# A change to a kernel

A Trainium2 kernel in raw Bass. Each change is traced through the code before it is run; then its result is given, and at the end why.

## The inputs

From the reference program:

~~~python
kernel_name = 'mk_gnn_resnorm_d2_gnn_r8_799a5f'
~~~

The reference program's inputs, by name, type and shape:

~~~text
x: float32 [6250, 48]
src: int32 [200000]
dst: int32 [200000]
edge_attr_40: float32 [200000, 40]
edge_weight: float32 [200000]
node_type_119: int32 [6250]
node_vec: float32 [6250]
L0_gnn_Wq: float32 [4, 48, 48]
L0_gnn_gq: float32 [4, 48]
L0_gnn_bq: float32 [4, 48]
L0_gnn_Wk: float32 [4, 48, 48]
L0_gnn_gk: float32 [4, 48]
L0_gnn_bk: float32 [4, 48]
L0_gnn_Wm: float32 [4, 48, 48]
L0_gnn_Wu: float32 [4, 96, 48]
L0_gnn_go: float32 [4, 48]
L0_gnn_bo: float32 [4, 48]
L0_gnn_F1W: float32 [40, 48]
L0_gnn_F1b: float32 [48]
L0_gnn_F2W: float32 [48, 48]
L0_gnn_F2b: float32 [48]
L0_gnn_gn: float32 [48]
L0_gnn_bn: float32 [48]
L0_gnn_emb: float32 [119, 32]
L0_gnn_adapt: float32 [32, 32]
~~~

## The kernel

This version passes the check below. Parts that the changes do not touch are left out, as marked.

~~~python
from contextlib import ExitStack
import concourse.bass as bass
from concourse import mybir
F32 = mybir.dt.float32
I32 = mybir.dt.int32
BF16 = mybir.dt.bfloat16
ALU = mybir.AluOpType
ACT = mybir.ActivationFunctionType
AX = mybir.AxisListType.X
P = 128
N = 6250
E = 200000
H = 48
RBF = 40
L = 4
GF = 32
# ... lines 17 to 19 left out
T = 1568
S = P * T
TC = 28
PAIRS = T // TC // 2
WROW = 172
C_DST, C_SRC, C_MULT, C_HC, C_G = 40, 41, 43, 76, 124
DW = 81
ST = 50
# ... lines 28 to 30 left out
RQ = 4
# ... lines 32 to 37 left out
class Chain:
    def __init__(self, eng, sem, base=0):
        self.eng, self.sem, self.base, self.k = eng, sem, base, 0
    def link(self, ins):
        self.k += 1
        ins.then_inc(self.sem, 1)
        self.eng.wait_ge(self.sem, self.base + self.k)
    def last(self, per):
        assert self.k == per, (self.k, per)
def flat(ap):
    return ap.rearrange("p a b -> p (a b)")
def build(nc, a):
    root = ExitStack()
    with root:
        def sb(name, shape, dt=F32, ctx=root):
            return ctx.enter_context(nc.sbuf_tensor(name, shape, dt))
        def sem(name, ctx=root):
            return ctx.enter_context(nc.semaphore(name))
# ... lines 56 to 58 left out
                def _(pool):
                    for s in sems:
                        nc.gpsimd.sem_clear(s)
        def two(name, ctx=root):
            return [sem(f"{name}{h}", ctx) for h in range(2)]
        psum = root.enter_context(nc.psum_tensor("banks", [P, 8 * 512], F32))
        bank = [psum[:, i * 512:(i + 1) * 512] for i in range(8)]
        wide = nc.dram_tensor("edge_rows_by_src", (S, WROW), F32, kind="Internal").ap()
        ea_s = nc.dram_tensor("edge_attr_by_src", (S, RBF), F32, kind="Internal").ap()
        dst_s = nc.dram_tensor("dst_by_src", (S, 1), I32, kind="Internal").ap()
        bydst = nc.dram_tensor("edges_by_dst", (S, 2), I32, kind="Internal").ap()
        fill = nc.dram_tensor("fill_rows", (S + NN, H), F32, kind="Internal").ap()
        filld = nc.dram_tensor("dst_fill_rows", (S + NN, DW), F32, kind="Internal").ap()
        state = nc.dram_tensor("state_rows", (S + P + 1, ST), F32, kind="Internal").ap()
# ... lines 73 to 80 left out
        before = sb("before", [P, P])
        after = sb("after", [P, P])
# ... lines 83 to 90 left out
        const_chain = sem("const_chain")
        iota_done = sem("iota_done")
# ... lines 93 to 97 left out
            def _(pool):
                nc.gpsimd.iota(iota_i[:, :], [[1, P]], base=0, channel_multiplier=0).then_inc(iota_done, 1)
                nc.gpsimd.iota(pidx_i[:, :], [[0, 1]], base=0, channel_multiplier=1).then_inc(iota_done, 1)
            @block.vector
            def _(dve):
                c = Chain(dve, const_chain)
                c.link(nc.vector.memset(zero_b[:, :], 0.0))
                c.link(nc.vector.memset(minus_b[:, :], -1.0))
                c.link(nc.vector.memset(ones[:, :], 1.0))
                dve.wait_ge(iota_done, 2)
                c.link(nc.vector.tensor_copy(iota_f[:, :], iota_i[:, :]))
                c.link(nc.vector.tensor_copy(pidx[:, :], pidx_i[:, :]))
                c.link(nc.vector.tensor_copy(iota_b[:, :], iota_f[:, :]))
                for out, op in ((ident, ALU.is_equal), (ident_b, ALU.is_equal), (before, ALU.is_lt),
                                (after, ALU.is_gt)):
                    c.link(nc.vector.tensor_scalar(out[:, :], iota_f[:, :], pidx[:, 0:1], None, op))
                c.link(nc.vector.tensor_single_scalar(not_after[:, :], after[:, :], -1.0, ALU.add))
# ... lines 115 to 127 left out
        def counts():
# ... lines 129 to 132 left out
            with ExitStack() as sems_ctx, ExitStack() as clear_ctx, ExitStack() as ctx:
                def s_(name, shape, dt=F32):
                    return sb(f"{name}_cn", shape, dt, ctx)
                used = []
                def m_(name):
                    used.append(sem(f"{name}_cn", sems_ctx))
# ... lines 139 to 173 left out
                chain, wchain, sine = m_("chain"), m_("wchain"), m_("sine")
                zeroed, zero_d, zero_s = m_("zeroed"), m_("zero_d"), m_("zero_s")
                emb_ps, emb_sb, ee_dma, ee_rows = m_("emb_ps"), m_("emb_sb"), m_("ee_dma"), sem("ee_rows")
# ... lines 177 to 180 left out
                paired, pairs_out, filled, first_got = m_("paired"), m_("pairs_out"), sem("filled"), sem("first_got")
# ... lines 182 to 200 left out
                def _(sp):
# ... lines 202 to 217 left out
                    with sp.Fori(0, T // TC) as i:
                        sp.dma_start(filld_v[:, bass.ds(i * (TC * DW), TC * DW)], zeros[:, :]).then_inc(zero_d, 16)
                    fill_v = fill[0:S, :].rearrange("(p t) f -> p (t f)", p=P)
# ... lines 221 to 269 left out
                def _(pe):
                    def hold():
# ... lines 272 to 340 left out
                def _(act):
                    act.wait_ge(emb_sb, 2)
                    act.dma_start(elems, ee[0:NELEM, :]).then_inc(ee_dma, 16)
                    for key in range(2):
# ... lines 345 to 358 left out
                        if key == 0:
# ... lines 360 to 364 left out
                            nc.scalar.copy(pairs[:, :, 1], dst_i[:, :]).then_inc(paired, 1)
                @block.vector
                def _(dve):
# ... lines 368 to 424 left out
                    nc.vector.tensor_copy(embT[:, 0:NELEM], misc_ps[0:GF, 0:NELEM]).then_inc(emb_sb, 1)
                    dve.wait_ge(emb_ps, 2)
                    nc.vector.tensor_copy(ee[0:NELEM, GF:2 * GF], misc_ps[0:NELEM, 128:128 + GF]).then_inc(emb_sb, 1)
# ... lines 428 to 433 left out
                    nc.vector.tensor_copy(drow[:, :, 1 + GF:DW], x_n[:, :, :]).then_inc(rows_built, 1)
# ... lines 435 to 451 left out
                    nc.vector.tensor_reduce(falls[:, :], w_key[:, :], AX, ALU.add).then_inc(falls_ok, 1)
# ... lines 453 to 462 left out
        def gather_by_dst(mm_):
            with ExitStack() as ctx:
# ... lines 465 to 467 left out
                hold = mm_("gather_hold")[0]
# ... lines 469 to 471 left out
                def _(dve):
                    for h in range(2):
                        nc.vector.sem_inc(put[h], 16)
                    with dve.Fori(0, PAIRS) as i:
                        for h in range(2):
                            dve.wait_ge(put[h], 16 * i + 16)
                            nc.vector.tensor_copy(ix[h][:, :], dst_i[:, bass.ds((2 * i + h) * TC, TC)]
                                                  ).then_inc(want[h], 1)
                @block.gpsimd
                def _(pool):
                    with pool.Fori(0, PAIRS) as i:
                        for h in range(2):
                            pool.wait_ge(want[h], i + 1)
                            nc.gpsimd.sem_inc(hold, 1)
                            for t in range(TC):
                                nc.gpsimd.indirect_dma_start(
                                    out=gx[h][:, t * DW:(t + 1) * DW], out_offset=None, in_=dnodes,
                                    in_offset=bass.IndirectOffsetOnAxis(ap=ix[h][:, t:t + 1], axis=0)
                                ).then_inc(got[h], 16)
                @block.sync
                def _(sp):
                    with sp.Fori(0, PAIRS) as i:
                        for h in range(2):
                            sp.wait_ge(got[h], 16 * TC * i + 16 * TC)
                            sp.dma_start(filld_v[:, bass.ds((2 * i + h) * TC * DW, TC * DW)], gx[h][:, :]
                                         ).then_inc(put[h], 16)
                    for h in range(2):
                        sp.wait_ge(put[h], 16 * PAIRS + 16)
                @block.scalar
                def _(act):
                    act.wait_ge(put[0], 16 * PAIRS + 16)
                @block.tensor
                def _(pe):
                    pe.wait_ge(put[0], 16 * PAIRS + 16)
        def sort_by_dst(m_, mm_):
            with ExitStack() as ctx:
# ... lines 508 to 519 left out
                prod = s_("prod", [P, RT, NB])
# ... lines 521 to 530 left out
                sent = [sem(f"sent_d{q}") for q in range(RQ)]
# ... lines 532 to 549 left out
                def _(sp):
                    krow = a["dst_rows"]
                    def load(i, q):
                        k = RQ * i + q
                        sp.dma_start(keyrow[q % 2][:, :],
                                     krow[:, bass.ds(k * (RT * P), RT * P)].broadcast_to([P, RT * P])
                                     ).then_inc(key_dma[q % 2], 16)
# ... lines 557 to 570 left out
                def _(act):
                    with act.Fori(0, RLOOPS) as i:
                        for q in range(RQ):
                            h, n = q % 2, (RQ // 2) * i + q // 2 + 1
                            c0 = (RQ * i + q) * RT
                            act.wait_ge(turned[h], n)
                            nc.scalar.copy(lo1T[h][:, :], bank_bf(turn_ps[h])).then_inc(turned_sb[h], 1)
                            act.wait_ge(rows_free[q], i + 1)
                            nc.scalar.copy(rows[q][:, :, 0], src_i[:, bass.ds(c0, RT)])
                            nc.scalar.copy(rows[q][:, :, 1], dst_i[:, bass.ds(c0, RT)]).then_inc(payload[q], 1)
                @block.gpsimd
                def _(pool):
                    with pool.Fori(0, RLOOPS) as i:
                        for q in range(RQ):
                            pool.wait_ge(pos_ok[q], i + 1)
                            pool.wait_ge(payload[q], i + 1)
                            nc.gpsimd.sem_inc(go, 1)
                            for j in range(RT):
                                nc.gpsimd.indirect_dma_start(
                                    out=bydst,
                                    out_offset=bass.IndirectOffsetOnAxis(ap=pos[q][:, j:j + 1], axis=0),
                                    in_=rows[q][:, j, :], in_offset=None).then_inc(sent[q], 16)
# ... lines 593 to 615 left out
                def _(dve):
# ... lines 617 to 630 left out
                    per = RQ * (1 + (RT - 1) + 3)
# ... lines 632 to 662 left out
        def place():
            with ExitStack() as sems_ctx, ExitStack() as clear_ctx, ExitStack() as ctx:
                def s_(name, shape, dt=F32):
                    return sb(f"{name}_pl", shape, dt, ctx)
                used = []
                def m_(name):
                    used.append(sem(f"{name}_pl", sems_ctx))
# ... lines 670 to 678 left out
                prod = s_("prod", [P, RT, NB])
# ... lines 680 to 683 left out
                ea = [s_(f"ea_{h}", [P, RT * RBF]) for h in range(2)]
# ... lines 685 to 702 left out
                sent = [sem(f"sent_s{q}") for q in range(RQ)]
                go, pe_go, chain = m_("go"), m_("pe_go"), m_("chain")
# ... lines 705 to 710 left out
                ea_v = a["edge_attr"].rearrange("(p t) f -> p (t f)", p=P)
# ... lines 712 to 722 left out
                def _(sp):
                    def load(i, q):
                        k, h = RQ * i + q, q % 2
                        sp.dma_start(new_d[h][:, :, :], filld_v[:, bass.ds(k * (RT * DW), RT * DW)]
                                     ).then_inc(new_in[h], 16)
                        sp.dma_start(ea[h][:, :], ea_v[:, bass.ds(k * (RT * RBF), RT * RBF)]).then_inc(ea_in[h], 16)
                    sp.wait_ge(zero_w, 2)
                    for o in range(2):
                        sp.dma_start(f1w[o * RBF:(o + 1) * RBF, o * H:(o + 1) * H], a["f1w"]).then_inc(w_in, 16)
# ... lines 732 to 767 left out
                def _(pe):
                    def hold():
# ... lines 770 to 826 left out
                def _(act):
                    act.wait_ge(prep, 6)
                    with act.Fori(0, RLOOPS) as i:
                        for q in range(RQ):
# ... lines 831 to 833 left out
                            row = rows[q]
# ... lines 835 to 841 left out
                            nc.scalar.copy(lo1T[:, :], turn_ps[:, :]).then_inc(lo1T_sb, 1)
                            act.wait_ge(eaT_ps, n)
                            nc.scalar.copy(eaT[:, :], eaT_b[0:2 * RBF, :]).then_inc(eaT_sb, 1)
# ... lines 845 to 861 left out
                def _(dve):
# ... lines 863 to 874 left out
                    per = RQ * 5
                    with dve.Fori(0, RLOOPS) as i:
                        c = Chain(dve, chain, per * i)
                        for q in range(RQ):
                            h, n = q % 2, RQ * i + q + 1
                            k = RQ * i + q
                            row = rows[q]
# ... lines 882 to 892 left out
                            nc.vector.tensor_copy(vcd[:, :], dsc[h][:, :, RT]).then_inc(c.sem, 1)
# ... lines 894 to 897 left out
                            nc.vector.tensor_tensor(
                                row[:, :, C_HC:C_G], dsc[h][:, 1 + GF:DW, 1:RT + 1].rearrange("p f t -> p t f"),
                                cm[h][:, :].unsqueeze(2).broadcast_to([P, RT, H]), ALU.mult).then_inc(hc_ok, 1)
# ... lines 901 to 911 left out
                            nc.vector.tensor_tensor(
                                row[:, :, C_G:WROW], gate_b[:, 0:RT * H].rearrange("p (t f) -> p t f", f=H),
                                row[:, :, C_HC:C_G], ALU.mult).then_inc(gate_used, 1)
                        c.last(per)
        counts()
        with ExitStack() as sems_ctx, ExitStack() as clear_ctx:
            used = []
            def m_(name):
                used.append(sem(f"{name}_un", sems_ctx))
# ... lines 921 to 929 left out
        passes(nc, a, root, sb, sem, cleared, two, psum, bank, (wide, ea_s, dst_s, bydst, fill, state, nodes, qnodes),
               (iota_f, pidx, ident, ones, count, first_i[0], last_i))
def pass_sems(two, sem):
# ... lines 933 to 935 left out
    for kind in ("layer", "nbr"):
        d["g_landed", kind] = two(f"g_landed_{kind}")
        d["chain", kind] = sem(f"pass_chain_{kind}")
    return d
def passes(nc, a, root, sb, sem, cleared, two, psum, bank, tabs, cst):
    wide, ea_s, dst_s, bydst, fill, state, nodes, qnodes = tabs
    iota_f, pidx, ident, ones, count, first_i, last_i = cst
    srcf = sb("srcf", [P, T])
    NT = T // TC
    same = sb("same", [P, NT, TC + 1])
    same_row = flat(same[:, :, :])
    def flags(k, zero=0):
        return same_row[:, bass.ds(k * (TC + 1) + 1 - zero, TC + zero)]
    ce_ps = psum[:, 0:(H + 1) * (TC + 1)].rearrange("p (f t) -> p f t", f=H + 1)
    es_ps = psum[:, 1424:1424 + TC]
    cq_ps = psum[:, 3 * 512:3 * 512 + H * (TC + 1)].rearrange("p (f t) -> p f t", f=H)
    cs_ps = [psum[:, b * 512:b * 512 + (H + 1) * (TC + 1)].rearrange("p (f t) -> p f t", f=H + 1) for b in (0, 3)]
    cf_ps = [psum[:, b * 512:b * 512 + H * (TC + 1)].rearrange("p (f t) -> p f t", f=H) for b in (0, 3)]
    logm = sb("logm", [P, T])
    hc = sb("hc", [P, NB, HC])
    GW = 2 * TC * 2 * H
    arena = sb("arena", [P, 2 * GW])
    g_all = arena[:, 0:GW].rearrange("p (a t f) -> p a t f", a=2, t=TC)
    pf_all = arena[:, GW:2 * GW].rearrange("p (a f) -> p a f", a=4)
# ... lines 960 to 962 left out
    ea = [sb(f"ea{h}", [P, TC, RBF]) for h in range(2)]
    di = [sb(f"di{h}", [P, TC], I32) for h in range(2)]
    er = [arena[:, 0:TC * WROW].rearrange("p (t f) -> p t f", t=TC), sb("er1", [P, TC, WROW])[:, :, :]]
    pair_i = [sb(f"pair_i{h}", [P, TC, 2], I32) for h in range(2)]
    qi = [sb(f"qi{h}", [P, H, TC + 1]) for h in range(2)]
    v = [sb(f"v{h}", [P, H + 1, TC + 1]) for h in range(2)]
    so = [sb(f"so{h}", [P, TC, ST]) for h in range(2)]
    sc = [sb(f"sc{h}", [P, TC]) for h in range(2)]
    mx = [sb(f"mx{h}", [P, TC + 1]) for h in range(2)]
    k1 = [sb(f"k1{h}", [P, TC + 1]) for h in range(2)]
# ... lines 973 to 975 left out
    qc = sb("qc", [P, H])
    vc = sb("vc", [P, H + 1])
    mc = sb("mc", [P, 1])
    kc = sb("kc", [P, 1])
    first_key = sb("first_key", [P, 1], I32)
# ... lines 981 to 985 left out
    fix_i = sb("fix_i", [P, 1], I32)
# ... lines 987 to 1004 left out
    gn = sb("gn", [P, 2, H])
    dis = sb("dis", [P, NB])
    PS = pass_sems(two, sem)
    setup_dma, setup_chain = sem("setup_dma"), sem("setup_chain")
    kc_ready, kc_dma, began = sem("kc_ready"), sem("kc_dma"), sem("began")
    go, pe_go = sem("pool_go"), sem("pe_go")
    def root_site(name):
        return sem(f"var_{name}"), sem(f"std_{name}")
    with ExitStack() as ctx:
        block = ctx.enter_context(nc.Block())
        wide_v = wide.rearrange("(p t) f -> p t f", p=P)
        @block.sync
        def _(sp):
            sp.dma_start(first_key[:, :], wide_v[:, 0, C_SRC:C_SRC + 1].bitcast(I32),
                         allow_slow_non_contiguous=True).then_inc(setup_dma, 16)
            sp.wait_ge(kc_ready, 1)
            sp.dma_start(kc[1:P, :], wide_v[0:P - 1, T - 1, C_SRC + 1:C_SRC + 2],
                         allow_slow_non_contiguous=True).then_inc(kc_dma, 16)
            sp.dma_start(hc[:, :, 0:H], a["x_nodes"]).then_inc(kc_dma, 16)
            sp.dma_start(gn[:, :, :], a["gnbn"].rearrange("(o a) f -> o a f", o=1).broadcast_to([P, 2, H])
                         ).then_inc(kc_dma, 16)
            sp.wait_ge(kc_dma, 48)
        @block.gpsimd
        def _(pool):
            pool.wait_ge(setup_dma, 16)
            nc.gpsimd.indirect_dma_start(
                out=qc[:, :], out_offset=None, in_=qnodes,
                in_offset=bass.IndirectOffsetOnAxis(ap=first_key[:, 0:1], axis=0)).then_inc(began, 16)
            pool.wait_ge(began, 16)
            nc.gpsimd.sem_inc(go, 1)
        @block.vector
        def _(dve):
            c = Chain(dve, setup_chain)
            c.link(nc.vector.memset(kc[:, :], -1.0))
            nc.vector.sem_inc(kc_ready, 1)
            for h in range(2):
                for name in ("rows_used", "g_used", "qi_ready", "prod_done", "so_ready"):
                    nc.vector.sem_inc(PS[name][h], 1)
            for h in range(2):
                c.link(nc.vector.memset(so[h][:, :, :], 0.0))
            c.link(nc.vector.memset(wu[:, :], 0.0))
            c.link(nc.vector.memset(hc[:, :, H:HC], 0.0))
            c.link(nc.vector.memset(same[:, :, 0], 0.0))
            for tile, value in ((vc, 0.0), (mc, 0.0), (prevf, -1.0)):
                c.link(nc.vector.memset(tile[:, :], value))
# ... lines 1050 to 1177 stand in the diff
        rows_v = (bydst if kind == "nbr" else ea_s).rearrange("(p t) f -> p t f", p=P)
        dst_v = dst_s.rearrange("(p t) o -> p (t o)", p=P)
        fill_v = fill[0:S, :].rearrange("(p t) f -> p (t f)", p=P)
        state_v = state[0:S, :].rearrange("(p t) f -> p t f", p=P)
        keyed = kind == "nbr"
        rbuf = pair_i if kind == "nbr" else ea
        def rows_in(n):
            return 32 * n if kind == "layer" else 16 * n + 16 * L * PAIRS
        with ExitStack() as ctx:
            block = ctx.enter_context(nc.Block())
            @block.sync
            def _(sp):
                with sp.Fori(0, PAIRS) as i:
                    for h in range(2):
                        n = done * PAIRS + i + 1
                        k = 2 * i + h
                        sp.wait_ge(m["rows_used"][h], n)
                        sp.dma_start(rbuf[h][:, :, :], rows_v[:, bass.ds(k * TC, TC), :]
                                     ).then_inc(m["row_landed"][h], 16)
                        if kind == "layer":
                            sp.dma_start(di[h][:, :], dst_v[:, bass.ds(k * TC, TC)]).then_inc(m["row_landed"][h], 16)
                            sp.wait_ge(m["qi_ready"][h], n)
                            sp.dma_start(pf_all[:, 2 + h, :], fill_v[:, bass.ds(k * (TC * H), TC * H)]
                                         ).then_inc(m["fill_landed"][h], 16)
            @block.gpsimd
            def _(pool):
                with pool.Fori(0, PAIRS) as i:
                    for h in range(2):
                        n = done * PAIRS + i + 1
                        pool.wait_ge(m["row_landed"][h], rows_in(n))
                        pool.wait_ge(m["g_used"][h], n)
                        nc.gpsimd.sem_inc(go, 1)
                        for t in range(TC):
                            if kind == "nbr":
                                idx, src, out = pair_i[h][:, t, 0:1], qnodes, g_all[:, h, t, 0:H]
                            else:
                                idx = di[h][:, t:t + 1]
                                src, out = nodes, g_all[:, h, t, :]
                            nc.gpsimd.indirect_dma_start(
                                out=out, out_offset=None, in_=src,
                                in_offset=bass.IndirectOffsetOnAxis(ap=idx, axis=0)
                            ).then_inc(m["g_landed", kind][h], 16)
            @block.scalar
            def _(act):
                def spread(i, h):
                    n = done * PAIRS + i + 1
# ... lines 1224 to 1226 left out
                    else:
                        act.wait_ge(m["prod_done"][h], n)
                        act.wait_ge(m["flags_ready"][h], i + 1)
                    nc.scalar.copy((cq_ps if kind == "layer" else cf_ps[h])[:, :, :],
                                   flags(k, 1).unsqueeze(1).broadcast_to([P, H, TC + 1])
                                   ).then_inc(m["cf_ready"][h], 1)
                    if kind == "nbr":
                        act.wait_ge(m["g_landed", kind][h], 16 * TC * (run * PAIRS + i + 1))
                        nc.scalar.copy(v[h][:, 0:H, 1:TC + 1], g_all[:, h, :, 0:H].rearrange("p t f -> p f t")
                                       ).then_inc(m["g_used"][h], 1)
                    else:
                        act.wait_ge(m["fill_landed"][h], 16 * n)
                        nc.scalar.copy(qi[h][:, :, 1:TC + 1],
                                       pf_all[:, 2 + h, :].rearrange("p (t f) -> p f t", f=H)
                                       ).then_inc(m["qi_ready"][h], 1)
                def exponentials(i, h):
                    act.wait_ge(m["s_ready"][h], run * PAIRS + i + 1)
                    nc.scalar.activation(es_ps, d2[h][:, :], ACT.Exp)
                    nc.scalar.activation(ce_ps[:, :, 1:TC + 1],
                                         d1[h][:, :].unsqueeze(1).broadcast_to([P, H + 1, TC]), ACT.Exp
                                         ).then_inc(m["coef_ready"][h], 1)
                def store(i, h):
                    n = done * PAIRS + i + 1
                    act.wait_ge(m["v_done"][h], n)
                    w = H if kind == "nbr" else H + 1
                    if kind == "layer":
                        nc.scalar.copy(so[h][:, :, H + 1], mx[h][:, 1:TC + 1])
                    nc.scalar.copy(so[h][:, :, 0:w].rearrange("p t f -> p f t"), v[h][:, 0:w, 1:TC + 1]
                                   ).then_inc(m["so_ready"][h], 1)
                    act.wait_ge(m["so_ready"][h], n + 1)
                    act.dma_start(state_v[:, bass.ds((2 * i + h) * TC, TC), :], so[h][:, :, :]
                                  ).then_inc(m["so_stored"][h], 16)
                def stored(i):
                    for h in range(2):
                        act.wait_ge(m["so_stored"][h], 16 * (done * PAIRS + i + 1))
                with act.Fori(0, PAIRS) as i:
                    for h in range(2):
                        spread(i, h)
                        if kind == "layer":
                            exponentials(i, h)
                        store(i, h)
                    stored(i)
            @block.vector
            def _(dve):
                per = {"layer": 31, "nbr": 4}[kind]
                with dve.Fori(0, PAIRS) as i:
                    c = Chain(dve, m["chain", kind], (run * PAIRS + i) * per)
                    for h in range(2):
                        n = done * PAIRS + i + 1
                        k = 2 * i + h
                        gh = g_all[:, h, :, :]
                        prod = pf_all[:, h, :].rearrange("p (t f) -> p t f", f=H)
                        dve.wait_ge(m["row_landed"][h], rows_in(n))
                        if keyed:
                            keys = pair_i[h][:, :, 1]
                            nc.vector.tensor_copy(srcf[:, bass.ds(k * TC, TC)], keys)
                            nc.vector.tensor_copy(k1[h][:, 0:1], kc[:, :])
                            c.link(nc.vector.tensor_copy(k1[h][:, 1:TC + 1], keys))
                            nc.vector.tensor_copy(kc[:, :], k1[h][:, TC:TC + 1])
                            nc.vector.tensor_tensor(flags(k), k1[h][:, 1:TC + 1],
                                                    k1[h][:, 0:TC], ALU.is_equal).then_inc(m["flags_ready"][h], 1)
                        if kind == "layer":
                            if h == 0:
                                c.link(nc.vector.memset(ce_ps[:, :, 0], 0.0))
                            dve.wait_ge(m["g_landed", kind][h], 16 * TC * (run * PAIRS + i + 1))
# ... lines 1292 to 1294 left out
                            dve.wait_ge(m["qi_ready"][h], n + 1)
                            dve.wait_ge(m["cf_ready"][h], n)
# ... lines 1297 to 1303 left out
                            nc.vector.tensor_reduce(sc[h][:, :], prod, AX, ALU.add).then_inc(m["prod_done"][h], 1)
# ... lines 1305 to 1309 left out
                            dve.wait_ge(m["so_ready"][h], n)
# ... lines 1311 to 1322 left out
                            dve.wait_ge(m["coef_ready"][h], run * PAIRS + i + 1)
# ... lines 1324 to 1329 left out
                        else:
                            dve.wait_ge(m["so_ready"][h], n)
                            dve.wait_ge(m["flags_ready"][h], i + 1)
                            dve.wait_ge(m["cf_ready"][h], n)
# ... lines 1334 to 1339 left out
                        nc.vector.tensor_tensor_scan(flat(v[h][:, 0:w, :]), flat(coef[:, 0:w, :]),
                                                     flat(v[h][:, 0:w, :]), 0.0, ALU.mult, ALU.add
                                                     ).then_inc(m["v_done"][h], 1)
                        dve.wait_ge(m["v_done"][h], n)
                        if keyed:
                            nc.vector.tensor_copy(vc[:, 0:w], v[h][:, 0:w, TC]).then_inc(m["prod_done"][h], 1)
# ... lines 1346 to 1349 left out
    def crossings(tag):
        with ExitStack() as ctx:
            chain, shifted, wanted, turned = (sem(f"{n}_{tag}") for n in
# ... lines 1353 to 1355 left out
            def _(sp):
                sp.wait_ge(wanted, 1)
                sp.dma_start(prevf[1:P, :], lastf[0:P - 1, :]).then_inc(shifted, 16)
                sp.wait_ge(shifted, 16)
            @block.tensor
            def _(pe):
                pe.wait_ge(wanted, 2)
                nc.tensor.matmul(bank[0][0:H + 1, 0:P], ones[:, 0:H + 1], diag[:, :], start=True, stop=True
                                 ).then_inc(turned, 1)
            @block.vector
            def _(dve):
                c = Chain(dve, chain)
                c.link(nc.vector.memset(mc[:, :], 0.0))
                nc.vector.tensor_copy(lastf[:, :], srcf[:, T - 1:T]).then_inc(wanted, 1)
# ... lines 1370 to 1389 left out
            if tag == "init":
                @block.scalar
                def _(act):
                    act.wait_ge(chain, 2)
                    nc.scalar.activation(logm[:, :], logm[:, :], ACT.Ln)
    GB = 7
    NG = NB // GB
    fin_chain, parts, ps_ok, ex = sem("fin_chain"), sem("parts"), sem("fin_ps"), sem("fin_exp")
    fixed, fix_sent = sem("fix_got"), sem("fix_sent")
    ns_got = [sem(f"ns_got{g}") for g in range(NG)]
# ... lines 1400 to 1463 left out
    ts = {n: sem(n) for n in T_SEMS}
    turn_chain = {k: sem(f"turn_chain_{k}") for k in ("init", "layer", "last")}
    w_dma, wq_dma, w_ok, w_sb = sem("w_dma"), sem("wq_dma"), sem("w_ok"), sem("w_sb")
    node_dma, q_dma, x_dma = sem("node_dma"), sem("q_dma"), sem("x_dma")
    fill_sent, qc_got = sem("fill_sent"), sem("qc_got")
# ... lines 1469 to 1491 left out
    def turnover(kind, l):
# ... lines 1493 to 1497 left out
        per = {"init": NG * 17 + 5, "layer": NG * 18 + 5, "last": NG * 22 + 4}[kind]
        def at(r, g):
            return r * NG + g + 1
        with ExitStack() as ctx:
            block = ctx.enter_context(nc.Block(no_gpsimd_drain=True))
# ... lines 1503 to 1556 left out
            def _(pe):
                def hold():
# ... lines 1559 to 1605 left out
            def _(act):
                fin_act(act, run)
                if has_z:
                    act.wait_ge(w_ok, l + 1)
                    nc.scalar.copy(wu[OFF:OFF + H, :], bank[7][OFF:OFF + H, 0:H]).then_inc(w_sb, 1)
# ... lines 1611 to 1652 left out
            def _(dve):
# ... lines 1654 to 1723 left out
                def rows_end(g):
                    if has_qk:
# ... lines 1726 to 1728 left out
                        for o in range(2):
                            x = rows144[:, g * GB:(g + 1) * GB, o * H:(o + 1) * H]
                            s_ = st_[:, :].rearrange("p (n o) -> p n o", o=2)[:, :, o]
                            nc.vector.tensor_tensor(x, x, s_.unsqueeze(2).broadcast_to([P, GB, H]), ALU.mult
                                                    ).then_inc(c.sem, 1)
                            c.k += 1
                        dve.wait_ge(c.sem, c.base + c.k)
# ... lines 1736 to 1771 left out
    end_chain, out_dma = sem("end_chain"), sem("out_dma")
    with ExitStack() as ctx:
        block = ctx.enter_context(nc.Block())
        run = L + 1
        @block.gpsimd
        def _(pool):
            fin_pool(run, 1)
        @block.tensor
        def _(pe):
            fin_pe(pe, run)
        @block.scalar
        def _(act):
            fin_act(act, run)
            for g in range(NG):
                act.wait_ge(ts["var_h"], run * NG + g + 1)
                nc.scalar.activation(stb[g % 2][:, :], stb[g % 2][:, :], ACT.Sqrt).then_inc(ts["std_h"], 1)
# ... lines 1788 to 1811 left out
        def _(sp):
            full = N // P
            for g in range(NG):
                sp.wait_ge(ts["row_ok"], run * NG + g + 1)
                n0, n1 = g * GB, min((g + 1) * GB, full)
                sp.dma_start(a["out"][n0 * P:n1 * P, :].rearrange("(n p) f -> p n f", p=P), xn[:, n0:n1, :]
                             ).then_inc(out_dma, 16)
            sp.dma_start(a["out"][full * P:N, :], xn[0:N - full * P, full, :]).then_inc(out_dma, 16)
            sp.wait_ge(out_dma, 16 * (NG + 1))
# ... lines 1821 to 1859 left out
~~~

## The check

Each version is built for the chip and then run in the instruction-level simulator with its race detector on. The run must end, and the outputs must be finite and agree with the reference within bounds. A version can fail by a data race, a semaphore race, a deadlock, NaN or inf, wrong values, a read of memory that it has not written, or a refusal by the build. The simulator fills memory that was never written with NaN and refuses most reads of bytes that still belong to an earlier tile.

## Change 1, to the kernel above

~~~diff
--- before.py
+++ after.py
@@ -1050,128 +1050,183 @@
     def init_pass():
         with ExitStack() as sems_ctx, ExitStack() as clear_ctx, ExitStack() as ctx:
             used = []
-            def two_(name):
-                used.extend(sem(f"{name}{h}_in", sems_ctx) for h in range(2))
-                return used[-2:]
+            def ring(name, k):
+                used.extend(sem(f"{name}{h}_in", sems_ctx) for h in range(k))
+                return used[-k:]
             clear_ctx.callback(cleared, used)
-            er_in, er_used, fill_in, qi_ready, cf_ready, flags_ready = (two_(n) for n in (
-                "er_in", "er_used", "fill_in", "qi_ready", "cf_ready", "flags_ready"))
-            sc_ok, v_done, so_ready, so_sent, ea_ready, ea_sent = (two_(n) for n in (
-                "sc_ok", "v_done", "so_ready", "so_sent", "ea_ready", "ea_sent"))
-            chain = two_("chain")[0]
+            er_in, er_used, ea_ready, ea_sent, flags_ready = (ring(n, 3) for n in (
+                "er_in", "er_used", "ea_ready", "ea_sent", "flags_ready"))
+            fill_in, qi_ready, sc_ok, t1_ok, cv_ready, v_done, so_ready, so_sent = (ring(n, 2) for n in (
+                "fill_in", "qi_ready", "sc_ok", "t1_ok", "cv_ready", "v_done", "so_ready", "so_sent"))
+            cq_ready, q_done, chain = (ring(n, 1)[0] for n in ("cq_ready", "q_done", "chain"))
+            er3 = [*er, sb("er2", [P, TC, WROW], F32, ctx)[:, :, :]]
+            ea3 = [*ea, sb("ea2", [P, TC, RBF], F32, ctx)]
+            di3 = [*di, sb("di2", [P, TC], I32, ctx)]
+            k13 = [*k1, sb("k12", [P, TC + 1], F32, ctx)]
+            CQW, CVW = GF * (TC + 1), (H + 1) * (TC + 1)
+            cq = psum[:, 0:CQW].rearrange("p (f t) -> p f t", f=GF)
+            cv = [psum[:, CQW + x * CVW:CQW + (x + 1) * CVW].rearrange("p (f t) -> p f t", f=H + 1) for x in range(2)]
             er_v = wide.rearrange("(p t) f -> p t f", p=P)
             fill_v = fill[0:S, :].rearrange("(p t) f -> p (t f)", p=P)
             state_v = state[0:S, :].rearrange("(p t) f -> p t f", p=P)
             ea_v = ea_s.rearrange("(p t) f -> p t f", p=P)
             dst_v = dst_s.rearrange("(p t) o -> p (t o)", p=P)
+            SIX = 6
+            LOOPS = (NT - 2) // SIX
+            assert SIX * LOOPS + 2 == NT
+            class Tile:
+                def __init__(self, i, j):
+                    self.k = SIX * i + j
+                    self.h, self.b = j % 2, j % 3
+                    self.n = (SIX // 2) * i + j // 2 + 1
+                    self.m = (SIX // 3) * i + j // 3 + 1
             block = ctx.enter_context(nc.Block())
             @block.sync
             def _(sp):
-                with sp.Fori(0, PAIRS) as i:
-                    for h in range(2):
-                        n, k = i + 1, 2 * i + h
-                        sp.wait_ge(er_used[h], n)
-                        sp.wait_ge(ea_ready[h], n)
-                        sp.dma_start(er[h], er_v[:, bass.ds(k * TC, TC), :]).then_inc(er_in[h], 16)
-                        sp.wait_ge(qi_ready[h], n)
-                        sp.dma_start(pf_all[:, 2 + h, :], fill_v[:, bass.ds(k * (TC * H), TC * H)]
-                                     ).then_inc(fill_in[h], 16)
+                def load(t):
+                    sp.wait_ge(er_used[t.b], t.m)
+                    sp.wait_ge(ea_ready[t.b], t.m)
+                    sp.dma_start(er3[t.b], er_v[:, bass.ds(t.k * TC, TC), :]).then_inc(er_in[t.b], 16)
+                    sp.wait_ge(qi_ready[t.h], t.n)
+                    sp.dma_start(pf_all[:, 2 + t.h, :], fill_v[:, bass.ds(t.k * (TC * H), TC * H)]
+                                 ).then_inc(fill_in[t.h], 16)
+                with sp.Fori(0, LOOPS) as i:
+                    for j in range(SIX):
+                        load(Tile(i, j))
+                for j in range(2):
+                    load(Tile(LOOPS, j))
+            @block.gpsimd
+            def _(pool):
+                def weigh(t):
+                    prod = pf_all[:, t.h, :].rearrange("p (t f) -> p t f", f=H)
+                    pool.wait_ge(sc_ok[t.h], t.n + 1)
+                    nc.gpsimd.tensor_tensor(
+                        prod, er3[t.b][:, :, C_HC:C_G], sc[t.h][:, :].unsqueeze(2).broadcast_to([P, TC, H]), ALU.mult
+                    ).then_inc(t1_ok[t.h], 1)
+                with pool.Fori(0, LOOPS) as i:
+                    for j in range(SIX):
+                        weigh(Tile(i, j))
+                for j in range(2):
+                    weigh(Tile(LOOPS, j))
             @block.scalar
             def _(act):
-                def keep(i, h):
-                    n, k = i + 1, 2 * i + h
-                    act.wait_ge(er_in[h], 16 * n)
-                    act.wait_ge(ea_sent[h], 32 * n)
-                    nc.scalar.copy(di[h][:, :], er[h][:, :, C_DST].bitcast(I32))
-                    nc.scalar.copy(ea[h][:, :, :], er[h][:, :, 0:RBF]).then_inc(ea_ready[h], 1)
-                    act.wait_ge(ea_ready[h], n + 1)
-                    act.dma_start(ea_v[:, bass.ds(k * TC, TC), :], ea[h][:, :, :]).then_inc(ea_sent[h], 16)
-                    act.dma_start(dst_v[:, bass.ds(k * TC, TC)], di[h][:, :]).then_inc(ea_sent[h], 16)
-                def spread(i, h):
-                    n, k = i + 1, 2 * i + h
-                    act.wait_ge(flags_ready[h], n)
-                    act.wait_ge(v_done[h], n)
-                    nc.scalar.copy(cs_ps[h][:, :, :], flags(k, 1).unsqueeze(1).broadcast_to([P, H + 1, TC + 1])
-                                   ).then_inc(cf_ready[h], 1)
-                    act.wait_ge(fill_in[h], 16 * n)
-                    act.wait_ge(sc_ok[h], n)
-                    nc.scalar.copy(qi[h][:, 0:GF, 1:TC + 1],
-                                   pf_all[:, 2 + h, :].rearrange("p (t f) -> p f t", f=H)[:, 0:GF, :]
-                                   ).then_inc(qi_ready[h], 1)
-                def store(i, h):
-                    n = i + 1
-                    act.wait_ge(v_done[h], n + 1)
-                    act.wait_ge(so_sent[h], 16 * n)
-                    nc.scalar.copy(so[h][:, :, 0:H + 1].rearrange("p t f -> p f t"), v[h][:, :, 1:TC + 1]
-                                   ).then_inc(so_ready[h], 1)
-                    act.wait_ge(so_ready[h], n + 1)
-                    act.dma_start(state_v[:, bass.ds((2 * i + h) * TC, TC), :], so[h][:, :, :]
-                                  ).then_inc(so_sent[h], 16)
-                keep(0, 0)
-                spread(0, 0)
-                with act.Fori(0, PAIRS - 1) as i:
-                    keep(i, 1)
-                    spread(i, 1)
-                    store(i, 0)
-                    keep(i + 1, 0)
-                    spread(i + 1, 0)
-                    store(i, 1)
-                keep(PAIRS - 1, 1)
-                spread(PAIRS - 1, 1)
-                store(PAIRS - 1, 0)
-                store(PAIRS - 1, 1)
+                def keep(t):
+                    act.wait_ge(er_in[t.b], 16 * t.m)
+                    act.wait_ge(ea_sent[t.b], 32 * t.m)
+                    nc.scalar.copy(di3[t.b][:, :], er3[t.b][:, :, C_DST].bitcast(I32))
+                    nc.scalar.copy(ea3[t.b][:, :, :], er3[t.b][:, :, 0:RBF]).then_inc(ea_ready[t.b], 1)
+                    act.wait_ge(ea_ready[t.b], t.m + 1)
+                    act.dma_start(ea_v[:, bass.ds(t.k * TC, TC), :], ea3[t.b][:, :, :]).then_inc(ea_sent[t.b], 16)
+                    act.dma_start(dst_v[:, bass.ds(t.k * TC, TC)], di3[t.b][:, :]).then_inc(ea_sent[t.b], 16)
+                def spread_v(t):
+                    act.wait_ge(flags_ready[t.b], t.m)
+                    act.wait_ge(v_done[t.h], t.n)
+                    nc.scalar.copy(cv[t.h], flags(t.k, 1).unsqueeze(1).broadcast_to([P, H + 1, TC + 1])
+                                   ).then_inc(cv_ready[t.h], 1)
+                def spread_q(t):
+                    act.wait_ge(flags_ready[t.b], t.m)
+                    act.wait_ge(q_done, t.k + 1)
+                    nc.scalar.copy(cq, flags(t.k, 1).unsqueeze(1).broadcast_to([P, GF, TC + 1])
+                                   ).then_inc(cq_ready, 1)
+                    act.wait_ge(fill_in[t.h], 16 * t.n)
+                    act.wait_ge(sc_ok[t.h], t.n)
+                    nc.scalar.copy(qi[t.h][:, 0:GF, 1:TC + 1],
+                                   pf_all[:, 2 + t.h, :].rearrange("p (t f) -> p f t", f=H)[:, 0:GF, :]
+                                   ).then_inc(qi_ready[t.h], 1)
+                def store(t):
+                    act.wait_ge(v_done[t.h], t.n + 1)
+                    act.wait_ge(so_sent[t.h], 16 * t.n)
+                    nc.scalar.copy(so[t.h][:, :, 0:H + 1].rearrange("p t f -> p f t"), v[t.h][:, :, 1:TC + 1]
+                                   ).then_inc(so_ready[t.h], 1)
+                    act.wait_ge(so_ready[t.h], t.n + 1)
+                    act.dma_start(state_v[:, bass.ds(t.k * TC, TC), :], so[t.h][:, :, :]
+                                  ).then_inc(so_sent[t.h], 16)
+                keep(Tile(0, 0))
+                spread_q(Tile(0, 0))
+                keep(Tile(0, 1))
+                spread_v(Tile(0, 0))
+                spread_q(Tile(0, 1))
+                with act.Fori(0, LOOPS) as i:
+                    for j in range(SIX):
+                        now, ahead = (Tile(i, x) if x < SIX else Tile(i + 1, x - SIX) for x in (j + 1, j + 2))
+                        keep(ahead)
+                        spread_v(now)
+                        spread_q(ahead)
+                        store(Tile(i, j))
+                spread_v(Tile(LOOPS, 1))
+                for j in range(2):
+                    store(Tile(LOOPS, j))
                 for h in range(2):
                     act.wait_ge(so_sent[h], 16 * PAIRS + 16)
-                    act.wait_ge(ea_sent[h], 32 * PAIRS + 32)
+                for b in range(3):
+                    act.wait_ge(ea_sent[b], 32 * ((NT - b + 2) // 3) + 32)
             @block.vector
             def _(dve):
-                for h in range(2):
-                    for s in (er_used, qi_ready, sc_ok, v_done, so_ready, ea_ready):
-                        nc.vector.sem_inc(s[h], 1)
-                    nc.vector.sem_inc(so_sent[h], 16)
-                    nc.vector.sem_inc(ea_sent[h], 32)
-                per = 2 * 8
-                with dve.Fori(0, PAIRS) as i:
-                    c = Chain(dve, chain, i * per)
-                    for h in range(2):
-                        n, k = i + 1, 2 * i + h
-                        row, keys = er[h], er[h][:, :, C_SRC + 1]
-                        mult = row[:, :, C_MULT]
-                        prod = pf_all[:, h, :].rearrange("p (t f) -> p t f", f=H)
-                        dve.wait_ge(er_in[h], 16 * n)
-                        nc.vector.tensor_copy(srcf[:, bass.ds(k * TC, TC)], keys)
-                        nc.vector.tensor_copy(logm[:, bass.ds(k * TC, TC)], mult)
-                        nc.vector.tensor_copy(k1[h][:, 0:1], kc[:, :])
-                        c.link(nc.vector.tensor_copy(k1[h][:, 1:TC + 1], keys))
-                        nc.vector.tensor_copy(kc[:, :], k1[h][:, TC:TC + 1])
-                        nc.vector.tensor_tensor(flags(k), k1[h][:, 1:TC + 1], k1[h][:, 0:TC], ALU.is_equal
-                                                ).then_inc(flags_ready[h], 1)
-                        dve.wait_ge(qi_ready[h], n + 1)
-                        c.link(nc.vector.tensor_copy(qi[h][:, 0:GF, 0], qc[:, 0:GF]))
-                        dve.wait_ge(cf_ready[h], n)
-                        c.link(nc.vector.tensor_tensor_scan(flat(qi[h][:, 0:GF, :]), flat(cs_ps[h][:, 0:GF, :]),
-                                                            flat(qi[h][:, 0:GF, :]), 0.0, ALU.mult, ALU.add))
-                        nc.vector.tensor_copy(qc[:, 0:GF], qi[h][:, 0:GF, TC])
-                        c.link(nc.vector.tensor_tensor(
-                            prod[:, :, 0:GF], qi[h][:, 0:GF, 1:TC + 1].rearrange("p f t -> p t f"),
-                            row[:, :, C_MULT + 1:C_HC], ALU.mult))
-                        nc.vector.tensor_reduce(sc[h][:, :], prod[:, :, 0:GF], AX, ALU.add).then_inc(sc_ok[h], 1)
-                        dve.wait_ge(sc_ok[h], n + 1)
-                        c.link(nc.vector.tensor_tensor(
-                            prod, row[:, :, C_HC:C_G], sc[h][:, :].unsqueeze(2).broadcast_to([P, TC, H]), ALU.mult))
-                        dve.wait_ge(so_ready[h], n)
-                        c.link(nc.vector.tensor_copy(v[h][:, H, 1:TC + 1], mult))
-                        c.link(nc.vector.tensor_copy(v[h][:, :, 0], vc[:, :]))
-                        nc.vector.tensor_tensor(
-                            v[h][:, 0:H, 1:TC + 1], prod.rearrange("p t f -> p f t"),
-                            row[:, :, C_G:WROW].rearrange("p t f -> p f t"), ALU.add).then_inc(er_used[h], 1)
-                        dve.wait_ge(er_used[h], n + 1)
-                        nc.vector.tensor_tensor_scan(flat(v[h][:, :, :]), flat(cs_ps[h][:, :, :]),
-                                                     flat(v[h][:, :, :]), 0.0, ALU.mult, ALU.add
-                                                     ).then_inc(v_done[h], 1)
-                        dve.wait_ge(v_done[h], n + 1)
-                        c.link(nc.vector.tensor_copy(vc[:, :], v[h][:, :, TC]))
+                for s in (*er_used, *ea_ready, q_done, *qi_ready, *sc_ok, *v_done, *so_ready):
+                    nc.vector.sem_inc(s, 1)
+                for s in so_sent:
+                    nc.vector.sem_inc(s, 16)
+                for s in ea_sent:
+                    nc.vector.sem_inc(s, 32)
+                def flags_of(c, t):
+                    keys, key = er3[t.b][:, :, C_SRC + 1], k13[t.b]
+                    dve.wait_ge(er_in[t.b], 16 * t.m)
+                    nc.vector.tensor_copy(srcf[:, bass.ds(t.k * TC, TC)], keys)
+                    nc.vector.tensor_copy(logm[:, bass.ds(t.k * TC, TC)], er3[t.b][:, :, C_MULT])
+                    nc.vector.tensor_copy(key[:, 0:1], kc[:, :])
+                    c.link(nc.vector.tensor_copy(key[:, 1:TC + 1], keys))
+                    nc.vector.tensor_copy(kc[:, :], key[:, TC:TC + 1])
+                    nc.vector.tensor_tensor(flags(t.k), key[:, 1:TC + 1], key[:, 0:TC], ALU.is_equal
+                                            ).then_inc(flags_ready[t.b], 1)
+                def scores(c, t):
+                    h, q_ = t.h, qi[t.h]
+                    prod = pf_all[:, h, :].rearrange("p (t f) -> p t f", f=H)
+                    dve.wait_ge(qi_ready[h], t.n + 1)
+                    c.link(nc.vector.tensor_copy(q_[:, 0:GF, 0], qc[:, 0:GF]))
+                    dve.wait_ge(cq_ready, t.k + 1)
+                    nc.vector.tensor_tensor_scan(flat(q_[:, 0:GF, :]), flat(cq), flat(q_[:, 0:GF, :]), 0.0,
+                                                 ALU.mult, ALU.add).then_inc(q_done, 1)
+                    dve.wait_ge(q_done, t.k + 2)
+                    nc.vector.tensor_copy(qc[:, 0:GF], q_[:, 0:GF, TC])
+                    c.link(nc.vector.tensor_tensor(
+                        prod[:, :, 0:GF], q_[:, 0:GF, 1:TC + 1].rearrange("p f t -> p t f"),
+                        er3[t.b][:, :, C_MULT + 1:C_HC], ALU.mult))
+                    nc.vector.tensor_reduce(sc[h][:, :], prod[:, :, 0:GF], AX, ALU.add).then_inc(sc_ok[h], 1)
+                    dve.wait_ge(sc_ok[h], t.n + 1)
+                def sums(c, t):
+                    h, v_ = t.h, v[t.h]
+                    prod = pf_all[:, h, :].rearrange("p (t f) -> p t f", f=H)
+                    dve.wait_ge(so_ready[h], t.n)
+                    c.link(nc.vector.tensor_copy(v_[:, H, 1:TC + 1], logm[:, bass.ds(t.k * TC, TC)]))
+                    c.link(nc.vector.tensor_copy(v_[:, :, 0], vc[:, :]))
+                    dve.wait_ge(t1_ok[h], t.n)
+                    nc.vector.tensor_tensor(
+                        v_[:, 0:H, 1:TC + 1], prod.rearrange("p t f -> p f t"),
+                        er3[t.b][:, :, C_G:WROW].rearrange("p t f -> p f t"), ALU.add).then_inc(er_used[t.b], 1)
+                    dve.wait_ge(er_used[t.b], t.m + 1)
+                    dve.wait_ge(cv_ready[h], t.n)
+                    nc.vector.tensor_tensor_scan(flat(v_[:, :, :]), flat(cv[h]), flat(v_[:, :, :]), 0.0,
+                                                 ALU.mult, ALU.add).then_inc(v_done[h], 1)
+                    dve.wait_ge(v_done[h], t.n + 1)
+                    c.link(nc.vector.tensor_copy(vc[:, :], v_[:, :, TC]))
+                per = SIX * 6
+                c = Chain(dve, chain)
+                flags_of(c, Tile(0, 0))
+                scores(c, Tile(0, 0))
+                flags_of(c, Tile(0, 1))
+                c.last(4)
+                with dve.Fori(0, LOOPS) as i:
+                    c = Chain(dve, chain, i * per + 4)
+                    for j in range(1, SIX + 1):
+                        now, ahead = (Tile(i, x) if x < SIX else Tile(i + 1, x - SIX) for x in (j, j + 1))
+                        scores(c, now)
+                        flags_of(c, ahead)
+                        sums(c, Tile(i, j - 1))
                     c.last(per)
+                c = Chain(dve, chain, LOOPS * per + 4)
+                scores(c, Tile(LOOPS, 1))
+                sums(c, Tile(LOOPS, 0))
+                sums(c, Tile(LOOPS, 1))
     def edge_pass(kind, run):
         m = PS
         done = run if kind == "layer" else L
~~~

### Trace

1. The hunks in order.
   - Semaphores: `ring(name, k)` replaces `two_`. There are five triple sets, eight pairs and three singles (`cq_ready`, `q_done`, `chain`).
   - Buffers: new third buffers `er2`, `ea2`, `di2`, `k12`.
   - PSUM: `cs_ps` is replaced by `cq` and `cv[0..1]`, packed back to back in `psum`.
   - Index: `Tile` gives h = j%2, b = j%3, n, m and k. SIX = 6, with LOOPS trips plus two tail tiles.
   - SP: loads go by tile.
   - Pool: a new block takes the `prod` multiply (`weigh`).
   - ACT: `keep`, `spread_v`, `spread_q`, `store` with a new skew.
   - DVE: `flags_of`, `scores`, `sums`, with sums one tile behind.

2. Tile arithmetic. T = 1568 and TC = 28 give NT = 56 and LOOPS = 54//6 = 9, and 6*9+2 = 56, so the assert holds. Tile(0,0): k=0, n=1, m=1. Tile(0,5): k=5, h=1, b=2, n=3, m=2. Tile(4,3): k=27, h=1, b=0, n=14, m=10. Tile(9,1): k=55, h=1, b=1, n=28, m=19. Per-h uses reach 28 and n stays continuous. For b, tiles 0,3,...,54 number 19, tiles 1,...,55 number 19, and tiles 2,...,53 number 18. The tail wait `(NT - b + 2) // 3` gives 19, 19, 18, which agrees.

3. Chain counts. `flags_of` links once, `scores` twice (qc column, product), `sums` three times. The preamble is 1+2+1 = 4, matching `c.last(4)`. The loop is six times 6 = 36 = `per`. The tail base is 9*36+4 = 328. No mismatch.

4. Can the start deadlock? DVE posts the initial credits. SP loads tile 0; ACT runs `keep(0)`. DVE `flags_of(0)` sets `flags_ready[0]`=1. ACT `spread_q(0)` needs `q_done`>=1 (credit), fill 16 and `sc_ok[0]`>=1 (credit). DVE `scores(0)` raises `q_done` to 2, then `flags_of(1)`. ACT `spread_q(1)` asks `q_done`>=2. In trip j=0, `keep(2)` uses er3[2], free by credit; `spread_v(1)` needs flags of 1; `spread_q(2)` needs `q_done`>=3 from `scores(1)` and flags of 2. DVE then reaches `sums(0)`, which needs `cv_ready[0]`>=1 (done) and `t1_ok[0]`>=1 from Pool. `store(0)` follows. SP `load(3)` waits `er_used[0]`>=2 from `sums(0)`, and `keep(3)` comes only in trip j=1. A middle trip repeats this shape. The tail does `scores(55)`, `sums(54)`, `sums(55)` against `spread_v(55)` and two stores. No cycle appears.

5. Pool operands. `er3[...C_HC:C_G]`, `sc` and `prod` are all SBUF fp32, and Pool touches no PSUM here. Is `prod` ready? `sc_ok[h]`>=n+1 follows the reduce that reads the product. `sums` waits `t1_ok[h]`>=n before reading `prod`, and only then increments `er_used`. The next writer of `prod[h]` and `sc[h]` is `scores(k+2)`, after `sums(k)` on DVE and its `er_used` wait. Ordered, so the new engine brings no race.

6. Other shared buffers. `logm` is written in `flags_of(k)`, with later Chain waits before `sums(k)` reads it, and it is written before the Ln stage. `qc` is read under a link before being rewritten after `q_done`; the product link follows before the next use. `ea2` and `di2` are written by `keep` before the DMAs that wait `ea_ready`>=m+1. `er2` is written by SP before any read (`er_in`). `k12` is fully written: columns 0 and 1..28. For `qi[h]`, `load(k+2)` waits `qi_ready`>=n+1 and `spread_q(k+2)` waits `sc_ok`>=n+1. All closed by those waits.

7. SBUF growth is 19264 + 4480 + 112 + 116 bytes = 23972 bytes per partition. The total is not formed, because many allocations are left out.

8. PSUM extents. CQW = 32*29 = 928, CVW = 49*29 = 1421. `cq` is columns 0..927, `cv[0]` 928..2348, `cv[1]` 2349..3769, below 4096. No bytes overlap. In banks of 512 columns: `cq` lies in banks 0 and 1; `cv[0]` begins at 928, inside bank 1 (512..1023), and ends in bank 4 (2048..2559); `cv[1]` begins at 2349, inside bank 4. So bank 1 is shared by `cq` and `cv[0]`, and bank 4 by `cv[0]` and `cv[1]`. The removed `cs_ps` began at banks 0 and 3, with 1421 columns each, and shared none.

9. Can ACT and DVE be in bank 4 together? ACT trip j runs `spread_v(j+1)`, writing `cv[(j+1)%2]`. Its waits are flags of j+1 and `v_done[h]`>=n, the scan of tile j-1. DVE `sums(j)` scans `cv[j%2]` after `cv_ready` for tile j, posted a trip earlier. For j=0, ACT writes `cv[1]` once flags of tile 1 exist and `v_done[1]` has its credit, while DVE may be in the scan of `cv[0]`. No wait by ACT ahead of this write names `sums(0)`, and no wait of `sums(0)` names this write. Middle trip j=26: `spread_v(27)` waits `v_done[1]`>=14, which is tile 25, not 26. Unordered on every trip.

10. Bank 1. `scores(2)` scans `cq` after `cq_ready`>=3, posted by `spread_q(2)` in ACT trip 0. ACT trip 1 then runs `keep(3)` and `spread_v(2)`, writing `cv[0]` from column 928. `keep(3)` waits on `load(3)`, which needs `er_used[0]` from `sums(0)`; `spread_v(2)` waits `flags_ready[2]`>=1 and `v_done[0]`>=2, tile 0. `scores(2)` comes after `sums(0)` on DVE and also needs only work already posted. Neither waits for the other, so the scan of `cq` and the write of `cv[0]` may meet in bank 1.

11. Does a common bank matter when columns differ? The Trainium skill's PSUM page says that ScalarE and VectorE on one bank and quadrant at once collide even at disjoint columns, and that guarding must go by bank, not address. All 128 partitions are used on both sides, so every quadrant coincides. The suspicion stands.

12. Weighing. Counts, hang risk, Pool ordering and first reads close. Semaphore clears go through `cleared`, with new names in `used`. The space total remains unseen. The fault met first is expected to be an unordered ACT write beside a DVE scan read in bank 1 or bank 4, from the first tiles on. The forecast is a PSUM bank conflict, reported as a data race.

Verdict before the run: it fails with a data race (chance of passing: 17 in 100).

### Result

The version failed with a data race.

~~~text
PsumBankConflict: PSUM bank conflict (core 0): Activation WRITE(banks) and the earlier DVE READ(banks) both use PSUM bank 1, partitions 0-31, and nothing orders them: the earlier instruction is DVE instruction #3054 and engine Activation is only synchronized with DVE instructions through #3052.
Prior Instruction I-4976 : DVE TensorScalarPtr wait:S[cq_ready0_in]>=1 out=[dt.float32@qi0_set:[[1392, 128], [1, 928]]] in=[dt.float32@banks_set:[[4096, 128], [1, 928]], 0, dt.float32@qi0_set:[[1392, 128], [1, 928]]] op0=AluOpType.mult reverse0=False op1=AluOpType.add reverse1=False apply_transpose=False is_tensor_scalar_addr=False is_scalar_tensor_tensor=True is_tensor_tensor_scan=True negate_second_output=False  update:S[q_done0_in]++1
Current Instruction I-4596 : ACT TensorCopy wait:S[v_done0_in]>=1 out=[dt.float32@banks_set+928:[[4096, 128], [1, 1421]]] in=[dt.float32@same_set:[[1624, 128], [0, 49], [1, 29]]]  update:S[cv_ready0_in]++1
~~~

## Trying a fix

Step 10 found this fault: DVE #3054 is the `cq` scan (928 columns from 0, `cq_ready0_in`), and Activation's write at `banks`+928, width 1421, is `cv[0]`. Bank 1 holds both. Whole banks per region cure it; step 9's bank 4 pair needs the same.

~~~diff
--- before.py
+++ after.py
@@ -1066,5 +1066,5 @@
             CQW, CVW = GF * (TC + 1), (H + 1) * (TC + 1)
             cq = psum[:, 0:CQW].rearrange("p (f t) -> p f t", f=GF)
-            cv = [psum[:, CQW + x * CVW:CQW + (x + 1) * CVW].rearrange("p (f t) -> p f t", f=H + 1) for x in range(2)]
+            cv = [psum[:, b * 512:b * 512 + CVW].rearrange("p (f t) -> p f t", f=H + 1) for b in (2, 5)]
             er_v = wide.rearrange("(p t) f -> p t f", p=P)
             fill_v = fill[0:S, :].rearrange("(p t) f -> p (t f)", p=P)
~~~

`cq` keeps banks 0 and 1; `cv[0]` takes columns 1024 to 2444 in banks 2 to 4, and `cv[1]` 2560 to 3980 in banks 5 to 7, inside 4096. Rewrites of each region already wait on `q_done` or `v_done`. No count or SBUF total changes. A second fault hidden behind the first, perhaps around Pool's `weigh`, is the remaining risk, but its waits close on reading, so a pass is likely. Chance of passing: 88 in 100.

The patched version passed the check.

The run confirms that giving each region whole banks removes the reported conflict, and that no second fault stood behind it in the simulator; the patched version was not run on a chip. The patch moves two regions and adds no wait, so the skew over three tiles and the Pool multiply stay. The three regions now touch all eight banks. The bank 4 pair is separated by the same line, though no run reported that pair.

## Why change 1 failed

The rule, in the Trainium skill's PSUM page, is that accesses by two engines must be ordered by bank and quadrant, even at disjoint columns. Before the change each half of `cs_ps` had three banks to itself, from banks 0 and 3, and `v_done` and `flags_ready` ordered its rewrites.

On trn2 the page reports an error and mostly wrong data for a colliding reader, while a write that collided only with a read landed intact.

The trace in hindsight. Step 8 decided it, with step 11 supplying the bank rule; both hold. Step 10 found the reported kind of pair, but at tile 2. The message is about tile 0, before the loop: ACT runs `spread_v(Tile(0, 0))` ahead of `spread_q(Tile(0, 1))`, whose wait for `q_done`>=2 is the first to name the scan in `scores(Tile(0, 0))`. The bank 4 pair of step 9 is also unordered in the code. Step 7 left the space total open; since the simulator ran, the build accepted it.

To carry over. When PSUM regions that different engines use are packed back to back, divide the first and last fp32 column of each by 512 and require an order between any two accesses by different engines that share a bank and quadrant, including those before the loop. Giving each region whole banks leaves only the accesses within one region to be ordered.
